# A change to a kernel

A Trainium2 kernel in raw Bass. Each change is traced through the code before it is run; then its result is given, and at the end why.

## The inputs

From the reference program:

~~~python
kernel_name = 'mk_decoder_postln_d2_seqx_r8_3af2d2'
~~~

The reference program's inputs, by name, type and shape:

~~~text
x: float32 [32, 64, 128]
ctx_1024: float32 [32, 64, 128]
mask_BxS2_ik0: int32 [32, 64]
L0_attn_Wk: float32 [128, 128]
L0_attn_Wq: float32 [128, 128]
L0_attn_Wv: float32 [128, 128]
L0_attn_Wo: float32 [128, 128]
L0_attn_bo: float32 [128]
L0_xattn_Wq: float32 [128, 128]
L0_xattn_Wk: float32 [128, 128]
L0_xattn_Wv: float32 [128, 128]
L0_xattn_Wo: float32 [128, 128]
L0_xattn_bo: float32 [128]
L0_ffn_Wg: float32 [128, 8]
L0_ffn_W1: float32 [8, 128, 256]
L0_ffn_W2: float32 [8, 256, 128]
L1_attn_Wq: float32 [128, 128]
L1_attn_bq: float32 [128]
L1_attn_Wk: float32 [128, 128]
L1_attn_bk: float32 [128]
L1_attn_Wv: float32 [128, 128]
L1_attn_bv: float32 [128]
L1_attn_Wg: float32 [128, 128]
L1_attn_bg: float32 [128]
L1_attn_gamma: float32 [16]
L1_xattn_Wq1: float32 [16, 128, 8]
L1_xattn_bq1: float32 [16, 8]
L1_xattn_Wk1: float32 [16, 128, 8]
L1_xattn_bk1: float32 [16, 8]
L1_xattn_Wv1: float32 [16, 128, 8]
L1_xattn_bv1: float32 [16, 8]
L1_xattn_Wo1: float32 [128, 128]
L1_xattn_bo1: float32 [128]
L1_xattn_Wq2: float32 [16, 128, 8]
L1_xattn_bq2: float32 [16, 8]
L1_xattn_Wk2: float32 [16, 128, 8]
L1_xattn_bk2: float32 [16, 8]
L1_xattn_Wv2: float32 [16, 128, 8]
L1_xattn_bv2: float32 [16, 8]
L1_xattn_Wo2: float32 [128, 128]
L1_xattn_bo2: float32 [128]
L1_ffn_gate_w1: float32 [128, 128]
L1_ffn_gate_b1: float32 [128]
L1_ffn_gate_w2: float32 [8, 128]
L1_ffn_gate_b2: float32 [8]
L1_ffn_W1: float32 [512, 128]
L1_ffn_b1: float32 [512]
L1_ffn_W2: float32 [128, 512]
L1_ffn_b2: float32 [128]
L1_ffn_TW1: float32 [8, 512, 128]
L1_ffn_Tb1: float32 [8, 512]
L1_ffn_TW2: float32 [8, 128, 512]
L1_ffn_Tb2: float32 [8, 128]
~~~

## The kernel

This version passes the check below. Parts that the changes do not touch are left out, as marked.

~~~python
from contextlib import ExitStack
import numpy as np
import concourse.bass as bass
from concourse import mybir
ALU = mybir.AluOpType
ACT = mybir.ActivationFunctionType
AX = mybir.AxisListType
F32 = mybir.dt.float32
I32 = mybir.dt.int32
U32 = mybir.dt.uint32
B, SEQ, D, H = 32, 64, 128, 16
HD = D // H
GB = 4
GT = GB * SEQ
TT = GT // 128
PAIR = 2
STREAMS = 2
STEPS = B // (GB * PAIR * STREAMS)
E0, HID0 = 8, 256
E1, HID1 = 8, 512
FT = HID1 // 128
ROOT8 = float(np.sqrt(np.float32(HD)))
SCALE = 1.0 / ROOT8
EPS = 1e-5
GELU_A, GELU_C = 0.044715, float(np.sqrt(2.0 / np.pi))
MINUS = -1e30
MASKED = ("a0", "c0", "s1")
ROUTE_STEPS = 10
SQUARES = ["a0q", "a0k", "a0v", "a0o", "c0q", "c0k", "c0v", "c0o", "r1q", "r1k", "r1v", "r1g",
           "s1q", "s1k", "s1v", "s1o", "c1q", "c1k", "c1v", "c1o", "f1g"]
N_SQ0 = 8
CONSTS = {"ident": 128, "causal": 512, "jmask": 4, "ones": 64, "iota": 8, "neghalf": 2}
CONSTS1 = {"cos": 64, "sin": 64, "diff": 512, "id32": 32, "sign": 1}
COLS = {"bq_r": 1, "bk_r": 1, "bqp_r": 1, "bkp_r": 1, "bq_s": 1, "bk_s": 1, "bo_s": 1, "bq_c": 1,
        "bk_c": 1, "gb1": 1, "b1": 4, "gb2": 2, "gamma": 4}
ROWS = {"bo_a": 128, "bo_c0": 128, "bg_r": 128, "bo_c1": 128, "b2": 128, "bv_r": 128, "bv_s": 128,
        "bv_c": 128}
def places(widths):
    at, out = 0, {}
    for name, w in widths.items():
        out[name] = (at, at + w)
        at += w
    return out, at
def attention(l):
    o = [("proj", l, 0), ("projv", l, 0), ("qk", l, 0), ("qk", l, 1), ("tp", l, 0)]
    if l == "r1":
        o.insert(2, ("gate", l, 0))
    o += [("qk", l, 2), ("pv", l, 0), ("tp", l, 1), ("qk", l, 3), ("pv", l, 1),
          ("tp", l, 2), ("pv", l, 2), ("tp", l, 3), ("pv", l, 3), ("oproj", l, 0)]
    if l == "s1":
        return o
    o += [("ln1", l, 0), ("ln2", l, 0), ("xt", l, 0)]
    return o + ([] if l == "c0" else [("xb", l, 0)])
def experts():
    o = [("logit", "m0", 0), ("w1", "m0", 0), ("route", "m0", 0), ("w1", "m0", 1)]
    for e in range(E0):
        o.append(("w2", "m0", e))
        if e + 2 < E0:
            o.append(("w1", "m0", e + 2))
    return o + [("ln1", "m0", 0), ("ln2", "m0", 0), ("xt", "m0", 0)]
def feedforward():
    f = "f1"
    return [("g1", f, 0), ("gcol", f, 0), ("mb", f, 0), ("gen1", f, 0), ("gen1", f, 1), ("u", f, 0), ("gen2", f, 0),
            ("ut", f, 0), ("gelu", f, 0), ("gen2", f, 1), ("gen1", f, 2), ("act", f, 0), ("gen1", f, 3), ("u", f, 1),
            ("out", f, 0), ("gen2", f, 2), ("ut", f, 1), ("gelu", f, 1), ("gen2", f, 3), ("act", f, 1), ("out", f, 1),
            ("ln1", f, 0), ("ln2", f, 0), ("store", f, 0)]
STAGES = ([("load", "in", 0), ("xb", "in", 0)] + attention("a0") + [("mask", "in", 0)] + attention("c0") + experts()
          + attention("r1") + attention("s1") + attention("c1") + feedforward())
def work(stage):
    s, l, b = stage
    before = {"c0": ("xt", "a0", 0), "m0": ("xt", "c0", 0), "r1": ("xt", "m0", 0), "s1": ("xt", "r1", 0),
              "c1": ("oproj", "s1", 0), "f1": ("xt", "c1", 0)}
    src = [before[l]] if l in before else []
    on = lambda *names: [(n, l, i) for n, i in names]
    if s == "load":
        return [("SP", 1, [], [], None, None)]
    if s == "mask":
        return [("DVE", 540, [], [("load", l, 0)], None, None)]
    if s == "xb":
        return [("Pool", 680, [], [("load" if l == "in" else "ln2", l, 0)], None, None)]
    if s == "proj":
        if l == "r1":
            return [("PE", 860, [], src, "M", None), ("PE", 860, [], src, "T", None), ("DVE", 790, [0], [], None, "M"),
                    ("DVE", 790, [1], [], None, "T"), ("Pool", 1220, [2, 3], [], None, None), ("ACT", 2830, [4], [], None, None)]
        masked = [("DVE", 340, [1], [("mask", "in", 0)], None, "T"), ("ACT", 1600, [3], [], None, None)]
        return [("PE", 430, [], src, "M", None), ("PE", 430, [], src, "T", None), ("ACT", 1430 if l in ("s1", "c1") else 1060, [0], [], None, "M")] + (
            masked if l == "c0" else [("ACT", 1800 if l in ("s1", "c1") else 1430, [1], [], None, "T")])
    if s == "projv":
        return [("PE", 560, [], src, "M", None), ("DVE", 660 if l in ("a0", "c0") else 810, [0], [], None, "M")]
    if s == "gate":
        return [("PE", 440, [], src, "Y", None), ("DVE", 340, [0], [], None, "Y"), ("ACT", 320, [1], [], None, None),
                ("DVE", 350, [2], [], None, None)]
    if s == "qk":
        first = on(("proj", 0)) + (on(("tp", b - 2)) if b > 1 else [])
        product = [("PE", 860, [], first, "S", None)]
        if l == "r1":
            return product + [("DVE", 620, [0], [], None, "S")]
        if l == "c1":
            return product + [("DVE", 1330, [0], [], None, "S"), ("ACT", 520, [1], [], None, None)]
        return product + [("DVE", 620, [0], [], None, "S"), ("DVE", 620, [1], [], None, None),
                          ("Pool", 1000, [2], [], None, None), ("ACT", 520, [3], [], None, None)]
    if s == "tp":
        first = on(("qk", b)) + (on(("gate", 0)) if l == "r1" else [])
        return [("PE", 435, [], first, "T", None), ("ACT", 500, [0], on(("pv", b - 1)) if b else [], None, "T")]
    if s == "pv":
        first = on(("tp", b)) + (on(("projv", 0)) if b == 0 else [])
        if l == "r1":
            return [("PE", 370, [], first, "Y", None), ("ACT", 100, [0], [], None, "Y")]
        return [("PE", 740, [], first, "Y", None), ("DVE", 730, [0], [], None, "Y")]
    if s == "oproj":
        first = on(("pv", GB - 1))
        if l == "s1":
            return [("PE", 440, [], first, "M", None), ("ACT", 300, [0], [], None, "M")]
        if l == "r1":
            return [("PE", 220, [], first, "M", None), ("DVE", 340, [0], on(("gate", 0)), None, "M"), ("DVE", 200, [1], [], None, None)]
        return [("PE", 440, [], first, "M", None), ("DVE", 340, [0], [("xb", {"a0": "in", "c0": "a0", "c1": "r1"}[l], 0)], None, "M")]
    if s == "ln1":
        first = {"m0": on(("w2", E0 - 1)), "f1": on(("out", 0), ("out", 1))}.get(l, on(("oproj", 0)))
# ... lines 119 to 146 left out
    if s == "gen2":
        return [("PE", 1860, [], on(("gcol", 0)) + (on(("out", b // 2 - 1)) if b > 1 else []), "T", None), ("DVE", 620, [0], [], None, "T")]
    if s == "u":
        return [("PE", 910, [], on(("gen1", 2 * b), ("gen1", 2 * b + 1)), "M", None), ("ACT", 500, [0], [], None, "M")]
    if s == "ut":
        return [("PE", 435, [], on(("u", b), ("mb", 0)), "Y", None), ("DVE", 620, [0], [], None, "Y")]
    if s == "gelu":
        return [("Pool", 1240, [], on(("ut", b)), None, None), ("DVE", 600, [0], [], None, None), ("ACT", 500, [1], [], None, None)]
    if s == "act":
        return [("DVE", 600, [], on(("gelu", b)), None, None)]
    assert s == "out"
    return [("PE", 1400, [], on(("act", b), ("gen2", 2 * b), ("gen2", 2 * b + 1)), "M", None), ("DVE", 200, [0], [("xb", "c1", 0)], None, "M")]
HOP = {"PE": 200, "DVE": 130, "ACT": 150, "Pool": 70, "SP": 0}
BEHIND = 12000
AHEAD = 0.02
NEAR = 2
def merged():
    groups = [(stream, k) for k in range(PAIR) for stream in range(STREAMS)]
    steps = {stage: work(stage) for stage in STAGES}
    rest, left = {}, 0
    for stage in reversed(STAGES):
        left += sum(ns for _, ns, _, _, _, _ in steps[stage])
        rest[stage] = left
    todo = {g: list(STAGES) for g in groups}
    ended = {g: {} for g in groups}
    free, bank_free, order = dict.fromkeys(("SP", "PE", "DVE", "ACT", "Pool"), 0.0), {}, []
    def place(g, stage):
        engines, banks, ends, start = dict(free), {}, [], None
        for engine, ns, after, first, take, give in steps[stage]:
            waits = [ends[i] for i in after] + [ended[g][f] for f in first] + [bank_free.get((g[0], take), (0, "SP"))]
            at = max([engines[engine]] + [end + HOP[e] + (50 if engine == "PE" and e != "PE" else 0) for end, e in waits])
            start = at if start is None else start
            ends.append((at + ns, engine))
            engines[engine] = at + ns
            if give:
                banks[g[0], give] = ends[-1]
        return start, engines, banks, max(ends)
    while any(todo.values()):
        best = None
        for i, g in enumerate(groups):
            near = todo[g][:NEAR]
            for n, stage in enumerate(near):
                if any(f in todo[g] for step in steps[stage] for f in step[3]) or any(o[0] == stage[0] for o in near[:n]):
                    continue
                start = place(g, stage)[0]
                idle = start - free["PE"] - (0 if steps[stage][0][0] == "PE" else 1000)
                behind = rest[stage] - BEHIND * i
                rank = (max(0, idle) - AHEAD * behind, -behind)
                if best is None or rank < best[0]:
                    best = rank, g, stage
        _, g, stage = best
        _, engines, banks, end = place(g, stage)
        free.update(engines)
        bank_free.update(banks)
        ended[g][stage] = end
        todo[g].remove(stage)
        order.append((g[0], stage + (g[1],)))
    return order
def signals(stage):
    s, l, b, k = stage
    if s == "load":
# ... lines 208 to 210 left out
    if s == "mask":
        return {"keep": 2}
    if s == "proj":
        return {"r1": {"full_M": 1, "free_M": 1, "full_T": 1, "free_T": 1, "rope": 1, "blocks": 1, "blocks_q": 1},
                "c0": {"full_M": 1, "free_M": 1, "full_T": 1, "free_T": 1, "blocks": 1}}.get(
                    l, {"full_M": 1, "free_M": 1, "full_T": 1, "free_T": 1})
    if s == "gate":
        return {"full_Y": 1, "free_Y": 1, "gtanh": 1, "gate": 1}
    if s == "qk":
        return {"full_S": 1, "free_S": 1} | ({} if l == "r1" else {"rowmax": 1, "p": 1}) | (
            {"shifted": 1} if l in MASKED else {})
    if s == "pv":
        return {"full_Y": 1, "free_Y": 1} | ({} if l == "r1" else {"recip": 1})
    if s == "oproj":
        return {"full_M": 1, "free_M": 1} | ({"resid": 1} if l == "r1" else {})
    if s == "ln1":
        return {"stats": 1, "moments": 1, "vareps": 1, "rstd": 1}
    if s == "ln2":
        return {"x": 1}
    if s == "logit":
# ... lines 231 to 250 left out
    def __init__(self, stages):
        self.stages, self.total, self.events = stages, {}, {}
        for stage in stages:
            for name, k in signals(stage).items():
                self.total[name] = self.total.get(name, 0) + k
                self.events.setdefault(name, []).append((stage, self.total[name]))
    def after(self, name, stage):
        return dict(self.events[name])[stage]
    def previous(self, name, stage):
        ev = self.events[name]
        i = [s for s, _ in ev].index(stage) - 1
        return (0, ev[i][1]) if i >= 0 else (1, ev[-1][1])
    def same_kind(self, stage, lag):
        kind = [s for s in self.stages if (s[0], s[3]) == (stage[0], stage[3])]
        i = kind.index(stage) - lag
        return (0, kind[i]) if i >= 0 else (1, kind[i])
def decoder_kernel(nc, x, xT, ctxT, mask, squares, consts, consts1, cols, rows, moe_g, moe_w1, moe_w2,
# ... lines 268 to 277 left out
    with ExitStack() as ctx:
        def sb(name, shape, dt=F32):
            return ctx.enter_context(nc.sbuf_tensor(name, shape, dt))
        def semaphore(name):
            return ctx.enter_context(nc.semaphore(name))
# ... lines 283 to 303 left out
        def W(name):
            return sq[:, SQUARES.index(name), :]
        def C(name):
            a, b = c_at[name]
            return con[:, a:b]
        def C1(name):
            a, b = c1_at[name]
            return con1[:, a:b]
        def V(name, p0=0, p1=128):
            a, b = v_at[name]
            return col[p0:p1, a:b]
        decay = C1("diff")
        def R(name, p0=0, p1=128, n=128):
            a, _ = r_at[name]
            return row[p0:p1, a:a + n]
        ident = C("ident")
        class Stream:
            pass
        order = merged()
        def stream(tag, number):
            s = Stream()
            s.tag, s.number = tag, number
            s.tally = Tally([stage for stream, stage in order if stream == number])
            s.sem = {k: semaphore(f"{tag}_{k}") for k in s.tally.total}
            s.bank = {k: ctx.enter_context(nc.psum_tensor(f"{tag}_{k}", [128, 512], F32)) for k in "MSTY"}
            s.own = [group(f"{tag}{k}") for k in range(PAIR)]
            return s
        def group(tag):
# ... lines 332 to 367 left out
            PT = u.PT[:, :, :, :].rearrange("p a b c -> p (a b c)")
            K = u.K[:, :, :, :].rearrange("p (e b) j k -> p e (b j k)", e=2)
# ... lines 370 to 387 left out
        loaded0 = semaphore("loaded0")
        loaded1 = semaphore("loaded1")
        loadedp = semaphore("loadedp")
        loaded2 = semaphore("loaded2")
        loadedc = semaphore("loadedc")
        loadedr = semaphore("loadedr")
        zeroed_q = semaphore("zeroed_q")
        zeroed_v = semaphore("zeroed_v")
        zeroed_b = semaphore("zeroed_b")
        gexp = semaphore("gexp")
        nsig = semaphore("nsig")
        decayed = semaphore("decayed")
        made = semaphore("made")
        LOADED0, LOADEDP, LOADED1, LOADED2 = 16, 3 * 16, 4 * 16, (6 + 8) * 16
        class Due:
            def __init__(self, count):
                self.count = count
        class Counts:
            def __init__(self, n):
                self.n, self.seen = n, {}
            def at(self, s, name, count, groups_back=0):
                n, total = self.n, s.tally.total[name]
                mark = count - groups_back * total
                if isinstance(n, int) and n < groups_back or self.seen.get((s.tag, name), -10**9) >= mark:
                    return None
                self.seen[s.tag, name] = mark
                return Due(n * total + mark)
            def done(self, s, name, stage):
                return self.at(s, name, s.tally.after(name, stage))
            def step(self, s, name, stage, left):
                return self.at(s, name, s.tally.after(name, stage) - left)
            def before(self, s, name, stage):
                back, count = s.tally.previous(name, stage)
                return self.at(s, name, count, back)
            def same_kind(self, s, name, stage, lag):
                back, other = s.tally.same_kind(stage, lag)
                return self.at(s, name, s.tally.after(name, other), back)
            def last_group(self, s, name, stage):
                return self.at(s, name, s.tally.after(name, stage), 1)
        def program(eng, emit):
            with eng.Fori(0, STEPS) as t:
                emit(t, Counts(t + 1))
        block = ctx.enter_context(nc.Block())
        @block.sync
        def _(sp):
            def load(step, w):
                for k in range(PAIR):
                    for s in streams:
                        u, at = s.own[k], (step, s.number, k)
                        if due := w.last_group(s, "hmean", ("g1", "f1", 0, k)):
                            sp.wait_ge(s.sem["hmean"], due.count)
                        sp.dma_start(u.xinT[:, :], xT_d[at]).then_inc(s.sem[f"loaded_xT{k}"], 16)
                        if due := w.last_group(s, "full_T", ("gen2", "f1", GB - 1, k)):
                            sp.wait_ge(s.sem["full_T"], due.count)
                        sp.dma_start(u.ctxT[:, :], ctxT_d[at]).then_inc(s.sem[f"loaded_ctx{k}"], 16)
                        if due := w.last_group(s, "full_M", ("out", "f1", 1, k)):
                            sp.wait_ge(s.sem["full_M"], due.count)
                        sp.dma_start(u.mask_i, mask_d[at].partition_broadcast(128)).then_inc(s.sem[f"loaded_mask{k}"], 16)
                        if due := w.last_group(s, f"stored{k}", ("store", "f1", 0, k)):
                            sp.wait_ge(s.sem[f"stored{k}"], due.count)
                        sp.dma_start(u.x[:, :, :], x_d[at]).then_inc(s.sem[f"loaded_x{k}"], 16)
            sp.dma_start(sq[:, 0:4, :], squares[:, 0:4, :]).then_inc(loaded0, 16)
            load(0, Counts(0))
# ... lines 451 to 467 left out
        def _(pe):
            mm = nc.tensor.matmul
            def source(s, l, k):
                u = s.own[k]
                return {"a0": u.xinT, "c1": u.hT}.get(l, u.xT)
            def wait_source(s, l, k, w):
                if l == "a0":
                    if due := w.done(s, f"loaded_xT{k}", ("load", "in", 0, k)):
                        pe.wait_ge(s.sem[f"loaded_xT{k}"], due.count)
                else:
                    before = {"c0": ("xt", "a0", 0, k), "m0": ("xt", "c0", 0, k), "r1": ("xt", "m0", 0, k),
                              "s1": ("xt", "r1", 0, k), "c1": ("oproj", "s1", 0, k), "f1": ("xt", "c1", 0, k)}[l]
                    if due := w.done(s, "free_M", before):
                        pe.wait_ge(s.sem["free_M"], due.count)
            def emit(t, w):
                for who, stage in order:
# ... lines 484 to 486 left out
                    M, S, T, Y = (s.bank[m] for m in "MSTY")
                    X = source(s, l, k)
                    if name == "proj":
# ... lines 490 to 503 left out
                        if l == "r1":
                            mm(M[:, GT:2 * GT], W(l + "k"), kX[:, :], start=True, stop=True).then_inc(s.sem["full_M"], 1)
                            if due := w.before(s, "free_T", stage):
                                pe.wait_ge(s.sem["free_T"], due.count)
                            mm(T[:, 0:GT], wrot[:, 0, :], X[:, :], start=True, stop=True)
                            mm(T[:, GT:2 * GT], wrot[:, 1, :], X[:, :], start=True, stop=True).then_inc(s.sem["full_T"], 1)
                        else:
                            mq.then_inc(s.sem["full_M"], 1)
                            if due := w.before(s, "free_T", stage):
                                pe.wait_ge(s.sem["free_T"], due.count)
                            mm(T[:, 0:GT], W(l + "k"), kX[:, :], start=True, stop=True).then_inc(s.sem["full_T"], 1)
                    elif name == "projv":
                        vX = u.ctxT if l in ("c0", "c1") else X
# ... lines 517 to 529 left out
                    elif name == "qk":
                        if l != "r1":
                            if due := w.done(s, "free_M", ("proj", l, 0, k)):
                                pe.wait_ge(s.sem["free_M"], due.count)
                            if due := w.done(s, "free_T", ("proj", l, 0, k)):
                                pe.wait_ge(s.sem["free_T"], due.count)
                        if l in ("r1", "c0"):
                            if due := w.done(s, "blocks", ("proj", l, 0, k)):
                                pe.wait_ge(s.sem["blocks"], due.count)
                        if l == "r1":
                            if due := w.done(s, "blocks_q", ("proj", l, 0, k)):
                                pe.wait_ge(s.sem["blocks_q"], due.count)
                        if due := w.before(s, "free_S", stage):
                            pe.wait_ge(s.sem["free_S"], due.count)
                        for qh in range(2):
                            last = mm(S[:, 256 * qh:256 * qh + 256], u.Q[:, 2 * b + qh, :, :].rearrange("p g q -> p (g q)"),
                                      u.K[:, b, :, :].rearrange("p j k -> p (j k)"), start=True, stop=True)
                        last.then_inc(s.sem["full_S"], 1)
                    elif name == "tp":
                        if l == "a0":
                            pe.wait_ge(loadedc, 16)
                        if due := w.done(s, "free_S" if l == "r1" else "p", ("qk", l, b, k)):
                            pe.wait_ge(s.sem["free_S" if l == "r1" else "p"], due.count)
                        if due := w.before(s, "free_T", stage):
                            pe.wait_ge(s.sem["free_T"], due.count)
                        for n in range(4):
# ... lines 556 to 598 left out
                    elif name == "logit":
                        wait_source(s, l, k, w)
                        if due := w.before(s, "free_M", stage):
                            pe.wait_ge(s.sem["free_M"], due.count)
                        for t in range(TT):
                            last = mm(M[:, E0 * t:E0 * t + E0], X[:, 128 * t:128 * t + 128], wg_sb[:, :], start=True, stop=True)
                        last.then_inc(s.sem["full_M"], 1)
                    elif name == "w1":
                        bank = "ST"[b % 2]
                        if due := w.before(s, "free_" + bank, stage):
                            pe.wait_ge(s.sem["free_" + bank], due.count)
                        for n in range(2):
                            last = mm(s.bank[bank][:, GT * n:GT * n + GT], w1_sb[:, b, 128 * n:128 * n + 128], X[:, :], start=True, stop=True)
                        last.then_inc(s.sem["full_" + bank], 1)
                    elif name == "w2":
                        bank = "YM"[b % 2]
                        if due := w.done(s, "hid", ("w1", l, b, k)):
                            pe.wait_ge(s.sem["hid"], due.count)
                        if due := w.before(s, "free_" + bank, stage):
# ... lines 618 to 623 left out
                    elif name == "g1":
                        wait_source(s, l, k, w)
                        if due := w.before(s, "free_M", stage):
                            pe.wait_ge(s.sem["free_M"], due.count)
                        mm(M[:, 0:GT], W("f1g"), X[:, :], start=True, stop=True).then_inc(s.sem["full_M"], 1)
                    elif name == "gcol":
                        if due := w.done(s, "hmean", ("g1", l, 0, k)):
# ... lines 631 to 655 left out
                    elif name == "u":
                        if due := w.done(s, "free_S", ("gen1", l, 2 * b + 1, k)):
                            pe.wait_ge(s.sem["free_S"], due.count)
                        if due := w.before(s, "free_M", stage):
                            pe.wait_ge(s.sem["free_M"], due.count)
# ... lines 661 to 690 left out
        def _(act):
            fn = nc.scalar.activation
            def emit(t, w):
                for who, stage in order:
# ... lines 695 to 697 left out
                    M, S, T, Y = (s.bank[m] for m in "MSTY")
                    if name == "proj":
# ... lines 700 to 727 left out
                        for j in range(4):
                            o, i = u.K[:, :, j, :], src.rearrange("p (b k) -> p b k", b=GB)
                            if bias is None:
                                last = fn(o, i, ACT.Copy, scale=C("jmask")[:, j:j + 1])
                            else:
                                last = fn(o, i, ACT.Identity, bias=bias[:, j:j + 1], scale=C("jmask")[:, j:j + 1])
                        last.then_inc(s.sem["blocks" if l in ("r1", "c0") else "free_T"], 1)
                    elif name == "gate":
                        if due := w.done(s, "free_Y", stage):
                            act.wait_ge(s.sem["free_Y"], due.count)
                        fn(u.gate[:, :, :], u.gz[:, :, :], ACT.Tanh, scale=0.5).then_inc(s.sem["gtanh"], 1)
                    elif name == "qk" and l != "r1":
                        if due := w.done(s, "free_S" if l == "c1" else "shifted", stage):
                            act.wait_ge(s.sem["free_S" if l == "c1" else "shifted"], due.count)
                        fn(u.P[:, b % 2, :], u.P[:, b % 2, :], ACT.Exp, scale=SCALE).then_inc(s.sem["p"], 1)
                    elif name == "tp":
                        if due := w.done(s, "full_T", stage):
                            act.wait_ge(s.sem["full_T"], due.count)
                        i = T[:, :].rearrange("p (a g q) -> p a g q", a=2, q=32)
                        o = u.PT[:, :, :, :].rearrange("p g a q -> p a g q")
                        fn(o, i, ACT.Copy).then_inc(s.sem["free_T"], 1)
                    elif name == "pv" and l == "r1":
                        if due := w.done(s, "full_Y", ("pv", l, b, k)):
                            act.wait_ge(s.sem["full_Y"], due.count)
                        fn(u.yT[:, SEQ * b:SEQ * b + SEQ], Y[:, 0:SEQ], ACT.Copy).then_inc(s.sem["free_Y"], 1)
                    elif name == "oproj" and l == "s1":
                        if due := w.done(s, "full_M", stage):
                            act.wait_ge(s.sem["full_M"], due.count)
                        fn(u.hT[:, :], M[:, 0:GT], ACT.Identity, bias=V("bo_s")).then_inc(s.sem["free_M"], 1)
                    elif name == "xt":
                        if due := w.done(s, "full_M", stage):
                            act.wait_ge(s.sem["full_M"], due.count)
                        fn(u.xT[:, :], M[:, 0:GT], ACT.Copy).then_inc(s.sem["free_M"], 1)
                    elif name == "logit":
                        if due := w.done(s, "free_M", stage):
                            act.wait_ge(s.sem["free_M"], due.count)
                        fn(u.lg[:, :, :], u.lg[:, :, :], ACT.Exp).then_inc(s.sem["lexp"], 1)
                    elif name == "w1":
                        bank = "ST"[b % 2]
                        if due := w.done(s, "full_" + bank, stage):
                            act.wait_ge(s.sem["full_" + bank], due.count)
                        if due := w.same_kind(s, "hid", stage, 2):
                            act.wait_ge(s.sem["hid"], due.count)
                        fn(u.hr[:, b % 2, :], s.bank[bank][:, :], ACT.Relu).then_inc(s.sem["free_" + bank], 1)
                    elif name == "g1":
                        if due := w.done(s, "full_M", stage):
                            act.wait_ge(s.sem["full_M"], due.count)
                        fn(u.gh[:, :], M[:, 0:GT], ACT.Relu, bias=V("gb1")).then_inc(s.sem["free_M"], 1)
                    elif name == "u":
                        if due := w.done(s, "full_M", stage):
                            act.wait_ge(s.sem["full_M"], due.count)
                        fn(u.us[:, b, :], M[:, :], ACT.Copy).then_inc(s.sem["free_M"], 1)
                    elif name == "gelu":
                        if due := w.done(s, "zcub", stage):
                            act.wait_ge(s.sem["zcub"], due.count)
                        fn(u.zz[:, b, :], u.zz[:, b, :], ACT.Tanh, scale=8 * GELU_A * GELU_C).then_inc(s.sem["tanh"], 1)
                    elif name == "store":
                        if due := w.done(s, "x", ("ln2", l, 0, k)):
# ... lines 786 to 790 left out
            act.dma_start(con[:, :], consts).then_inc(loadedc, 16)
            act.dma_start(row[:, :], rows.partition_broadcast(128)).then_inc(loadedr, 16)
            act.wait_ge(loadedp, LOADEDP)
            fn(dtmp[:, 0, :], V("gamma"), ACT.Exp, scale=-1.0).then_inc(gexp, 1)
            act.wait_ge(nsig, 3)
            for j in range(4):
# ... lines 797 to 806 left out
        def _(dve):
# ... lines 808 to 811 left out
            def take_wait():
                v.memset(scratch[:, :], 0.0)
            def emit(t, w):
                for who, stage in order:
# ... lines 816 to 818 left out
                    M, S, T, Y = (s.bank[m] for m in "MSTY")
                    P = u.P[:, b % 2, :]
# ... lines 821 to 826 left out
                    elif name == "proj" and l in ("r1", "c0"):
# ... lines 828 to 847 left out
                        elif l == "c0":
                            if due := w.done(s, "keep", ("mask", "in", 0, k)):
                                dve.wait_ge(s.sem["keep"], due.count)
                            if due := w.done(s, "full_T", stage):
                                dve.wait_ge(s.sem["full_T"], due.count)
                            tt(u.kz, T[:, 0:GT], u.keep, ALU.mult).then_inc(s.sem["free_T"], 1)
                    elif name == "projv":
                        if due := w.done(s, "full_M", stage):
# ... lines 856 to 870 left out
                    elif name == "gate":
                        if due := w.done(s, "full_Y", stage):
                            dve.wait_ge(s.sem["full_Y"], due.count)
                        tt(u.gz[:, :, :], Y[:, 0:GT].rearrange("p (t d) -> p t d", t=TT),
                           R("bg_r").unsqueeze(1).to_broadcast([128, TT, D]), ALU.add).then_inc(s.sem["free_Y"], 1)
                        if due := w.done(s, "gtanh", stage):
                            dve.wait_ge(s.sem["gtanh"], due.count)
                        stt(out=u.gate[:, :, :], in0=u.gate[:, :, :], scalar=1.0, in1=u.gz[:, :, :], op0=ALU.add, op1=ALU.mult)\
                            .then_inc(s.sem["gate"], 1)
                    elif name == "qk":
# ... lines 881 to 886 left out
                        if l == "r1":
                            tt(P, S[:, :], decay, ALU.mult).then_inc(s.sem["free_S"], 1)
                            continue
                        if l == "c1":
                            v.tensor_reduce(mx, S[:, :].rearrange(rows8, k=SEQ), AX.X, ALU.max).then_inc(s.sem["rowmax"], 1)
                            if due := w.done(s, "rowmax", stage):
                                dve.wait_ge(s.sem["rowmax"], due.count)
                            tt(P.rearrange(rows8, k=SEQ), S[:, :].rearrange(rows8, k=SEQ), mx.unsqueeze(2).to_broadcast([128, 8, SEQ]),
                               ALU.subtract).then_inc(s.sem["free_S"], 1)
                            continue
                        if l == "c0":
                            tt(P.rearrange(rows8, k=SEQ), S[:, :].rearrange(rows8, k=SEQ),
                               u.mbias[:, b, :].unsqueeze(1).to_broadcast([128, 8, SEQ]), ALU.add).then_inc(s.sem["free_S"], 1)
                        else:
                            tt(P, S[:, :], C("causal"), ALU.add).then_inc(s.sem["free_S"], 1)
                        if due := w.done(s, "free_S", stage):
                            dve.wait_ge(s.sem["free_S"], due.count)
                        v.tensor_reduce(mx, P.rearrange(rows8, k=SEQ), AX.X, ALU.max).then_inc(s.sem["rowmax"], 1)
                    elif name == "pv" and l != "r1":
                        if due := w.done(s, "full_Y", ("pv", l, b, k)):
                            dve.wait_ge(s.sem["full_Y"], due.count)
                        v.reciprocal(u.rz[:, b % 2, :], Y[:, SEQ:2 * SEQ]).then_inc(s.sem["recip"], 1)
                        if due := w.done(s, "recip", stage):
                            dve.wait_ge(s.sem["recip"], due.count)
                        tt(u.yT[:, SEQ * b:SEQ * b + SEQ], Y[:, 0:SEQ], u.rz[:, b % 2, :], ALU.mult)\
                            .then_inc(s.sem["free_Y"], 1)
                    elif name == "oproj" and l != "s1":
                        if due := w.done(s, "full_M", stage):
                            dve.wait_ge(s.sem["full_M"], due.count)
                        new = M[:, 0:GT].rearrange("p (t d) -> p t d", t=TT)
                        if l == "r1":
# ... lines 918 to 923 left out
                            if due := w.done(s, "x", ("ln2", "m0", 0, k)):
                                dve.wait_ge(s.sem["x"], due.count)
                            tt(u.r[:, :, :], u.r[:, :, :], u.x[:, :, :], ALU.add).then_inc(s.sem["resid"], 1)
                        else:
                            if due := w.done(s, "xb", ("xb", {"a0": "in", "c0": "a0", "c1": "r1"}[l], 0, k)):
                                dve.wait_ge(s.sem["xb"], due.count)
                            tt(u.r[:, :, :], new, u.xb[:, :, :], ALU.add).then_inc(s.sem["free_M"], 1)
                    elif name == "ln1":
                        if l == "r1":
# ... lines 933 to 952 left out
                        if due := w.done(s, "moments", stage):
                            dve.wait_ge(s.sem["moments"], due.count)
                        ts(u.ve[:, :], u.mv[:, :, 1], EPS, None, ALU.add).then_inc(s.sem["vareps"], 1)
                    elif name == "ln2":
                        if due := w.done(s, "rstd", ("ln1", l, 0, k)):
# ... lines 958 to 961 left out
                    elif name == "logit":
                        if due := w.done(s, "full_M", stage):
                            dve.wait_ge(s.sem["full_M"], due.count)
                        i = M[:, 0:TT * E0].rearrange("p (t e) -> p t e", t=TT)
                        v.tensor_reduce(u.lmx[:, :], i, AX.X, ALU.max).then_inc(s.sem["lmax"], 1)
                        if due := w.done(s, "lmax", stage):
                            dve.wait_ge(s.sem["lmax"], due.count)
                        tt(u.lg[:, :, :], i, u.lmx[:, :].unsqueeze(2).to_broadcast([128, TT, E0]), ALU.subtract).then_inc(s.sem["free_M"], 1)
                    elif name == "route":
                        step = [0]
                        def then(ins):
                            step[0] += 1
                            ins.then_inc(s.sem["routed"], 1)
                            if due := w.step(s, "routed", stage, ROUTE_STEPS - step[0]):
                                dve.wait_ge(s.sem["routed"], due.count)
# ... lines 977 to 997 left out
                        then(last)
                        tt(u.comb[:, :, :], u.pick[:, :, 0, :], u.pick[:, :, 1, :], ALU.add).then_inc(s.sem["comb"], 1)
                    elif name == "w2":
                        bank = "YM"[b % 2]
# ... lines 1002 to 1015 left out
                    elif name == "g1":
                        if due := w.done(s, "free_M", stage):
                            dve.wait_ge(s.sem["free_M"], due.count)
                        v.tensor_reduce(u.hm[:, :], u.gh[:, :].rearrange("p (b k) -> p b k", k=SEQ), AX.X, ALU.add).then_inc(s.sem["hmean"], 1)
                    elif name == "gcol":
                        if due := w.done(s, "full_M", stage):
# ... lines 1022 to 1033 left out
                    elif name == "gen1":
                        if due := w.done(s, "full_S", stage):
                            dve.wait_ge(s.sem["full_S"], due.count)
                        tt(u.mW1[b % 2], S[:, :], base1[:, :], ALU.add).then_inc(s.sem["free_S"], 1)
                    elif name == "gen2":
                        if due := w.done(s, "full_T", stage):
# ... lines 1040 to 1061 left out
                    elif name == "out":
                        if due := w.done(s, "full_M", stage):
                            dve.wait_ge(s.sem["full_M"], due.count)
                        if due := w.done(s, "xb", ("xb", "c1", 0, k)):
                            dve.wait_ge(s.sem["xb"], due.count)
                        tt(u.r[:, b, :], M[:, 0:D], u.xb[:, b, :], ALU.add).then_inc(s.sem["free_M"], 1)
            for s in streams:
                for u in s.own:
# ... lines 1070 to 1082 left out
            dve.wait_ge(gexp, 1)
            ts(dtmp[:, 1, :], dtmp[:, 0, :], 1.0, None, ALU.add).then_inc(nsig, 1)
            dve.wait_ge(nsig, 1)
            v.reciprocal(dtmp[:, 3, :], dtmp[:, 1, :]).then_inc(nsig, 1)
            dve.wait_ge(nsig, 2)
            ts(dtmp[:, 2, :], dtmp[:, 3, :], -1.0, None, ALU.mult).then_inc(nsig, 1)
            dve.wait_ge(decayed, 1)
            ts(decay, decay, SCALE, None, ALU.mult).then_inc(made, 1)
            dve.wait_ge(made, 1)
            dve.wait_ge(zeroed_v, STREAMS * PAIR)
            program(dve, emit)
        @block.gpsimd
        def _(pool):
            tt = nc.gpsimd.tensor_tensor
            def emit(t, w):
                for who, stage in order:
# ... lines 1099 to 1101 left out
                    if name == "xb":
# ... lines 1103 to 1110 left out
                        bias = {"in": "bo_a", "a0": "bo_c0", "r1": "bo_c1", "c1": "b2"}[l]
                        tt(u.xb[:, :, :], u.x[:, :, :], R(bias).unsqueeze(1).to_broadcast([128, TT, D]), ALU.add)\
                            .then_inc(s.sem["xb"], 1)
                    elif name == "proj" and l == "r1":
                        if due := w.done(s, "free_M", stage):
                            pool.wait_ge(s.sem["free_M"], due.count)
                        if due := w.done(s, "free_T", stage):
                            pool.wait_ge(s.sem["free_T"], due.count)
                        tt(u.rt1[:, :, :], u.rt1[:, :, :], u.rt2[:, :, :], ALU.add).then_inc(s.sem["rope"], 1)
                    elif name == "qk" and l in MASKED:
                        if due := w.done(s, "rowmax", stage):
                            pool.wait_ge(s.sem["rowmax"], due.count)
                        P = u.P[:, b % 2, :].rearrange("p (a k) -> p a k", k=SEQ)
                        tt(P, P, u.mx[:, b % 2, :].unsqueeze(2).to_broadcast([128, 8, SEQ]), ALU.subtract).then_inc(s.sem["shifted"], 1)
                    elif name == "ln1":
                        if due := w.done(s, "vareps", stage):
                            pool.wait_ge(s.sem["vareps"], due.count)
                        tt(u.rstd[:, :], u.ve[:, :], C("neghalf"), ALU.pow).then_inc(s.sem["rstd"], 1)
                    elif name == "w1":
                        if due := w.done(s, "free_" + "ST"[b % 2], stage):
                            pool.wait_ge(s.sem["free_" + "ST"[b % 2]], due.count)
                        bank = "YM"[b % 2]
                        if due := w.same_kind(s, "full_" + bank, ("w2", l, b, k), 2):
                            pool.wait_ge(s.sem["full_" + bank], due.count)
                        tt(u.hid[:, b % 2, :], u.hr[:, b % 2, :], u.hr[:, b % 2, :], ALU.mult).then_inc(s.sem["hid"], 1)
                    elif name == "gcol":
                        if due := w.done(s, "free_M", stage):
# ... lines 1138 to 1142 left out
                    elif name == "gelu":
                        if due := w.done(s, "free_Y", ("ut", l, b, k)):
                            pool.wait_ge(s.sem["free_Y"], due.count)
                        if due := w.same_kind(s, "act", ("act", l, b, k), 2):
                            pool.wait_ge(s.sem["act"], due.count)
                        tt(u.zz[:, b, :], u.z[:, b, :], u.z[:, b, :], ALU.mult).then_inc(s.sem["zsq"], 1)
            for s in streams:
                for name, count in s.tally.total.items():
# ... lines 1151 to 1160 left out
def _lay_out(i):
    f = lambda a: np.ascontiguousarray(np.asarray(a))
    def parity(w):
        return w.reshape(w.shape[:-1] + (H // 2, 2, HD)).swapaxes(-3, -2).reshape(w.shape)
    heads = lambda w: np.asarray(w).transpose(1, 0, 2).reshape(D, D)
    T = lambda name: np.asarray(i[name]).T
# ... lines 1167 to 1216 left out
def kernel(**inputs):
    import concourse.bacc as bacc
    from concourse.bass_utils import run_bass_kernel_spmd
    nc = bacc.Bacc("TRN2", target_bir_lowering=False, num_devices=1)
    arrays = {f"in_{k}": a for k, a in _lay_out(inputs).items()}
    args = [nc.dram_tensor(k, a.shape, mybir.dt.from_np(a.dtype), kind="ExternalInput").ap() for k, a in arrays.items()]
    out = nc.dram_tensor("out_dram", (B * SEQ, D), F32, kind="ExternalOutput").ap()
    decoder_kernel(nc, *args, out)
    got = run_bass_kernel_spmd(nc, [arrays], core_ids=[0]).results[0]["out_dram"]
    return got.reshape(B, SEQ, D)
~~~

## The check

Each version is built for the chip and then run in the instruction-level simulator with its race detector on. The run must end, and the outputs must be finite and agree with the reference within bounds. A version can fail by a data race, a semaphore race, a deadlock, NaN or inf, wrong values, a read of memory that it has not written, or a refusal by the build. The simulator fills memory that was never written with NaN and refuses most reads of bytes that still belong to an earlier tile.

## Change 1, to the kernel above

~~~diff
--- before.py
+++ after.py
@@ -157,8 +157,9 @@
     assert s == "out"
     return [("PE", 1400, [], on(("act", b), ("gen2", 2 * b), ("gen2", 2 * b + 1)), "M", None), ("DVE", 200, [0], [("xb", "c1", 0)], None, "M")]
 HOP = {"PE": 200, "DVE": 130, "ACT": 150, "Pool": 70, "SP": 0}
-BEHIND = 12000
+BEHIND = (0, 12000, 24000, 36000)
 AHEAD = 0.02
+WEIGHT = {"DVE": 0.2}
 NEAR = 2
 def merged():
     groups = [(stream, k) for k in range(PAIR) for stream in range(STREAMS)]
@@ -171,16 +172,17 @@
     ended = {g: {} for g in groups}
     free, bank_free, order = dict.fromkeys(("SP", "PE", "DVE", "ACT", "Pool"), 0.0), {}, []
     def place(g, stage):
-        engines, banks, ends, start = dict(free), {}, [], None
+        engines, banks, ends, start, held = dict(free), {}, [], None, 0
         for engine, ns, after, first, take, give in steps[stage]:
             waits = [ends[i] for i in after] + [ended[g][f] for f in first] + [bank_free.get((g[0], take), (0, "SP"))]
             at = max([engines[engine]] + [end + HOP[e] + (50 if engine == "PE" and e != "PE" else 0) for end, e in waits])
             start = at if start is None else start
+            held += WEIGHT.get(engine, 0) * (at - engines[engine])
             ends.append((at + ns, engine))
             engines[engine] = at + ns
             if give:
                 banks[g[0], give] = ends[-1]
-        return start, engines, banks, max(ends)
+        return start, held, engines, banks, max(ends)
     while any(todo.values()):
         best = None
         for i, g in enumerate(groups):
@@ -188,14 +190,14 @@
             for n, stage in enumerate(near):
                 if any(f in todo[g] for step in steps[stage] for f in step[3]) or any(o[0] == stage[0] for o in near[:n]):
                     continue
-                start = place(g, stage)[0]
+                start, held = place(g, stage)[:2]
                 idle = start - free["PE"] - (0 if steps[stage][0][0] == "PE" else 1000)
-                behind = rest[stage] - BEHIND * i
-                rank = (max(0, idle) - AHEAD * behind, -behind)
+                behind = rest[stage] - BEHIND[i]
+                rank = (max(0, idle) + held - AHEAD * behind, -behind)
                 if best is None or rank < best[0]:
                     best = rank, g, stage
         _, g, stage = best
-        _, engines, banks, end = place(g, stage)
+        _, _, engines, banks, end = place(g, stage)
         free.update(engines)
         bank_free.update(banks)
         ended[g][stage] = end
~~~

### Trace

1. Hunks in order.
 - Constants: `BEHIND` becomes the tuple `(0, 12000, 24000, 36000)`, and `WEIGHT = {"DVE": 0.2}` is new.
 - `place`: a running sum `held` is added and returned as the second of five values.
 - Candidate loop: `place(g, stage)[:2]`, `BEHIND[i]`, and `held` added to the rank.
 - Commit: the unpack takes five values.
 No buffer, bank, semaphore, shape or instruction is edited. Only the list from `merged()` can move, and it feeds every engine's `emit` and every `Tally`.

2. Python mechanics. `groups` has PAIR*STREAMS = 2*2 = 4 entries: (0,0), (1,0), (0,1), (1,1). So i runs 0..3 and `BEHIND[i]` stays in range. The old `BEHIND * i` gave 0, 12000, 24000, 36000, the same numbers. `return start, held, engines, banks, max(ends)` has five items. `[:2]` yields start and held, and `_, _, engines, banks, end` takes five. `held` starts at 0, and `WEIGHT.get(engine, 0)` gives 0 for engines other than DVE. Since `at` is a maximum that includes `engines[engine]`, every added gap is at least zero. This hunk is sound as Python.

3. What moves. The rank is now `max(0, idle) + held - AHEAD * behind`. A DVE gap of 3000 ns adds 600, equal to 30000 ns of `behind` at 0.02, so the order probably differs. What stays: the legality test `any(f in todo[g] ...)`, the ban on overtaking the same kind `o[0] == stage[0]`, and the window NEAR = 2. One stage at position 0 may still be overtaken repeatedly. The question is therefore whether every order the unchanged filter admits is safe.

4. Can the choice loop stall with `best` None? The stage at position 0 has dependencies only on stages earlier in STAGES. Those are already removed when it is first, so it is always a candidate.

5. Deadlock. PE, ACT, DVE and Pool walk the same `order`. PE's bank wait is `w.before(s, "free_M", stage)`, whose event is the previous one in that stream's own new tally; the first stage wraps to the previous loop trip. `w.done` targets are the stage itself or a producer, such as `("proj", l, 0, k)` for qk, which `first` forces earlier. r1 and c0 proj hold M while PE waits `free_T`, but that T belongs to an earlier stage. Waits point backward in one common order, so no cycle forms.

6. A possible forward wait is Pool in w1: `w.same_kind(s, "full_" + bank, ("w2", l, b, k), 2)`. The list places w2 0 before w1 2. If the left-out w1 dependencies allow a swap, Pool at w1 2 waits for PE's w2 0, which PE issues after w1 2, perhaps with stages of other groups between. That w2 needs `hid` of w1 0, which Pool has already produced. It resolves if no stage between them on PE waits for Pool's later work. The ban on same-kind overtaking stops w2 1 from passing a pending w2 0.

7. PSUM banks across k. Groups (s,0) and (s,1) share M, S, T and Y. In every printed stage the matmul waits for the prior `free_X`, and the last reader increments it: pv does `recip` first and puts `free_Y` on the multiply; logit puts `free_M` on the subtract; c1 qk puts `free_S` on the subtract after `rowmax`. Any interleaving of k=0 and k=1 is chained. `free_M` comes from both ACT and DVE, but each increment needs a new full_M, which needs the preceding free. Thus a count cannot be met by a different increment.

8. Skipped waits. `self.seen.get(...) >= mark` drops a wait when a larger mark was already waited for. The marks come from the new tally, so a changed k order changes both sides together. SP asks for k=0 then k=1: if `out` of k=1 now precedes k=0's, its mark is smaller and skipping is right, because the later bank use implies the earlier one. DMA completions use per-k semaphores such as `loaded_x{k}`, so no order between DMAs is assumed.

9. Attention buffers under reordering. P and mx are indexed `b % 2`. `first` of qk has `("tp", b - 2)` for b > 1. For b=2, PE issues tp 0 before qk 2, and the r1-or-other tp waits `free_S` or `p`. Matmuls complete in program order per the Trainium skill's TensorE page, so `full_S` of qk 2 implies the transposes of P[0] have finished reading. For mx, `p` of qk 0 follows Pool's `shifted`, so Pool's read is done too.

10. PT is single. ACT's tp waits only `full_T`, not pv. Could tp 1 now precede pv 0? Work gives `on(("pv", b - 1)) if b else []`, and the filter inspects every step's `first`. So pv 0 is issued before tp 1 on PE, and `full_T` of tp 1 implies that pv 0's reads ended, by the same completion order. For b=0, the previous layer's pv 3 precedes through oproj and that layer's source dependency. This closes.

11. Long delays. `xb` at position 0 may drift late. xb "in" reads `u.x` and is required by oproj a0 (`[("xb", {"a0": "in", ...`), while `u.x` is rewritten only in ln2 a0 after that. xb "a0" must precede oproj c0, xb "r1" precedes oproj c1, and xb "c1" precedes `out`; each earlier reader of `u.xb` lies behind the ln2 that xb waits for. `mask` may drift until proj c0's DVE step, whose `first` names it; DVE there also waits `keep`. `projv` precedes pv 0, whose oproj precedes any rewrite of xT. `gate` is in every r1 tp's `first`.

12. Feedforward. `mW1[b % 2]` is rewritten by gen1 2 after u 0 has read it. gen1's work line is left out, so that ordering entry cannot be read. The list has u 0 well before gen1 2, but drift of u 0 would need the hidden entry to stop it. A partial bound exists: at position 0, u 0 leaves `ut` 0 blocked because it needs u, whereas gen2 0 can pass; then ut 0 sits at position 1 and blocks. So gen1 2 cannot reach the window before u 0 leaves. The same reasoning holds gen1 3: u 1 behind it needs it. gen2 2 needs out 0 through `("out", b // 2 - 1)`, which protects the second set.

13. Prefetch. SP reloads ctxT after `full_T` of gen2 GB-1, mask_i after `full_M` of out 1, and x after `stored{k}`. Same-kind order keeps those stages last of their kinds. xinT follows `hmean` of g1, far beyond a0. Which buffers alias these in `group` is left out; the SP events themselves remain the last uses of their kinds.

14. Weighing. As long as every operand is still read after its own producer and before its next overwrite, the values computed cannot change, since the instructions per stage are untouched. The remaining risk is a race exposed by a new neighbouring pair resting on left-out dependency entries or aliases. The riskiest moved access is ACT's write of PT in tp b against PE's pv b-1, closed by `on(("pv", b - 1)) if b else []`. The forecast is that the reordered kernel should build, end and match; a data race would be the first alternative.

Verdict before the run: it passes the check (chance of passing: 90 in 100).

### Result

The version failed with a data race.

~~~text
RaceCondition: Single-core race (core 0)
READ(f0_xT) without proper synchronization with prior op WRITE(f0_xT) which is Activation instruction #121, but this READ is only synchronized with Activation instructions through #119.
Prior Instruction I-4262 : ACT Activation wait:S[f_full_M]>=R[Activation_tmp_4259] out=[dt.float32@f0_xT_set:[[256, 128], [1, 256]]] in=[dt.float32@f_M_set:[[512, 128], [1, 256]], 0, 1, 0] func=ActivationFunctionType.Copy  update:S[f_free_M]++1
Current Instruction I-1102 :  PE Matmult wait:S[f_free_S]>=R[PE_tmp_1099] out=[dt.float32@f_S_set:[[512, 128], [1, 256]]] in=[dt.float32@f0_xT_set:[[256, 128], [1, 256]], dt.float32@w1_sb_set:[[2048, 128], [1, 128]]] start_tensor_calc=True stop_tensor_calc=True tile_size=(128, 128) tile_position=(0, 0) 
~~~

## Trying a fix

The READ is PE Matmult I-1102: `w1_sb` and `f0_xT` into `f_S`, so an even `w1`. It waits only for `f_free_S`. The WRITE is ACT's `xt` copy I-4262, instruction #121, which updates `f_free_M`; PE is synchronised only through #119. The `w1` branch never calls `wait_source`; it leaned on `logit`, listed just before it. With NEAR = 2, `w1` 0 may enter while `logit` stands first; adding `held` to the rank likely lets it overtake, its left-out work entry permitting. PE then needs its own wait for `xt` c0. Waiting beside `X = source(s, l, k)` keeps the new order. `projv` and `gate` may similarly pass `proj`, and their waits are left out, so the same line covers their reads of `X`; it is redundant if they already wait.

~~~diff
--- before.py
+++ after.py
@@ -489,4 +489,6 @@
                     M, S, T, Y = (s.bank[m] for m in "MSTY")
                     X = source(s, l, k)
+                    if name in ("projv", "gate", "w1"):
+                        wait_source(s, l, k, w)
                     if name == "proj":
                         if l == "c0":
~~~

PE now waits for the `free_M` mark of `xt` c0 before `w1` reads `xT`, whichever of `logit` and `w1` comes first. The awaited stage precedes these readers in the common order, so no cycle should form, and `seen` drops repeats. No count or space changes. The remaining risk is a second race, hidden by this one, in another pair that relied on list order or on left-out lines. Chance of passing: 85 in 100.

The patched version passed the check.

The run confirms that with these waits the new order passes; it was not run on a chip. The `w1` wait cures the fault and keeps the change. Covering `projv` and `gate` guesses at left-out lines, and no run tested those waits alone. For c0 and c1 `projv` reads `u.ctxT`, not `X`, so a wait there may be surplus. The printed lines show no other place to mend.

## Why change 1 failed

The deciding rule comes from the Trainium skill's architecture overview: the engines run in parallel and synchronize only through semaphores. Before the change `logit` came first, and its `wait_source` had already made PE wait for the ACT copy, so `w1` could borrow that wait. The bank's own free mark tells of an earlier use of bank S, not of the write of xT. A chip could read the old xT and compute wrong values.

The trace in hindsight. No step visited the PE waits of `w1` before its read of `X`. Step 6 looked at `w1` only for Pool's wait on w2, and step 11 listed late stages (`xb`, `mask`, `projv`, `gate`) but not `logit`. Step 7 chained PSUM banks only, which says nothing of an SBUF operand.

It was assumed that a dependency in `first` suffices. That fixes only the order of emission; the engines wait only where `emit` says so. Within the window of `NEAR` = 2 stages, the filter printed in `merged()` forbids only going before a stage named in `first` and passing a stage of the same kind. The printed branches of `logit` and `w1` show the risk; that this schedule swaps the two was known only from the run.

Step 12's reason for gen1 3 was also wrong: u 1 needing it does not protect u 0's read. The ban on passing gen1 2 does. Step 14's PT pair was not the weak one, and its claim that the remaining risk rested on left-out dependency entries or aliases missed the wait absent from the printed `w1`.

To carry over. When a change lets a generated order move, check for each stage that may now go earlier whether its own emitted waits, or those of stages that still come before it on the same engine, cover every operand it reads or overwrites. A wait made by a stage that it may now pass no longer counts.
